# A change to a kernel

A Trainium2 kernel in raw Bass. Each change is traced through the code before it is run; then its result is given, and at the end why.

## The inputs

From the reference program:

~~~python
kernel_name = 'mk_seq_preln_d1_jaxref_r4_77cb8c'
_drawn_inputs = setup_inputs
def setup_inputs(seed: int=0):
    np.random.seed(seed)
    _w = jnp.asarray
    def _L0_attn_setup():
        import jax, jax.numpy as jnp
        import numpy as np
        BLOCK = 64
        EPS = 1e-06
        def _silu(x):
            return x * jax.nn.sigmoid(x)
        key = jax.random.key(seed)
        k1, k2, k3, k4 = jax.random.split(key, 4)
        embed_dim, hidden_dim = (512, 512)
        b, n, h = (2, 1024, 16)
        x = jax.random.normal(k1, (b, n, embed_dim), dtype=jnp.float32)
        slope_rate = jax.random.uniform(k2, (h, 1, 1), dtype=jnp.float32, minval=0.01, maxval=1.0)
        W_qkvu = jax.random.normal(k3, (4 * hidden_dim, embed_dim), dtype=jnp.float32) / np.sqrt(embed_dim)
        W_out = jax.random.normal(k4, (embed_dim, hidden_dim), dtype=jnp.float32) / np.sqrt(hidden_dim)
        return {'x': x, 'slope_rate': slope_rate, 'W_qkvu': W_qkvu, 'W_out': W_out}
    _L0_attn_in = _L0_attn_setup()
    def _L0_ffn_setup():
        import jax, jax.numpy as jnp
        import numpy as np
        HIDDEN = 512
        INTER = 1408
        B, S = (2, 512)
        def _ternary(key, shape):
            return jax.random.randint(key, shape, -1, 2).astype(jnp.float32)
        key = jax.random.key(seed)
        ks = jax.random.split(key, 7)
        x = jax.random.normal(ks[0], (B, S, HIDDEN), dtype=jnp.float32)
        gate_w = _ternary(ks[1], (INTER, HIDDEN))
        up_w = _ternary(ks[2], (INTER, HIDDEN))
        down_w = _ternary(ks[3], (HIDDEN, INTER))
        gate_s = jax.random.uniform(ks[4], (INTER,), minval=0.01, maxval=0.1, dtype=jnp.float32)
        up_s = jax.random.uniform(ks[5], (INTER,), minval=0.01, maxval=0.1, dtype=jnp.float32)
        down_s = jax.random.uniform(ks[6], (HIDDEN,), minval=0.01, maxval=0.1, dtype=jnp.float32)
        return {'x': x, 'gate_w': gate_w, 'up_w': up_w, 'down_w': down_w, 'gate_s': gate_s, 'up_s': up_s, 'down_s': down_s}
    _L0_ffn_in = _L0_ffn_setup()
    _d = {'L0_attn_x': _L0_attn_in['x'], 'L0_attn_slope_rate': _L0_attn_in['slope_rate'], 'L0_attn_W_qkvu': _L0_attn_in['W_qkvu'], 'L0_attn_W_out': _L0_attn_in['W_out'], 'L0_ffn_gate_w': _L0_ffn_in['gate_w'], 'L0_ffn_up_w': _L0_ffn_in['up_w'], 'L0_ffn_down_w': _L0_ffn_in['down_w'], 'L0_ffn_gate_s': _L0_ffn_in['gate_s'], 'L0_ffn_up_s': _L0_ffn_in['up_s'], 'L0_ffn_down_s': _L0_ffn_in['down_s']}
    _x0 = _d['L0_attn_x']
    _d['L0_attn_x'] = jax.random.normal(jax.random.fold_in(jax.random.key(seed), 1), (4, 1024, 512), dtype=_x0.dtype)
    del _x0
    return _d
def setup_inputs(seed=0):
    import zlib
    import numpy as np
    out = dict(_drawn_inputs(seed))
    spreads = {}
    factors = {}
    for name, (base, spread) in spreads.items():
        noise = np.random.default_rng([zlib.crc32(name.encode()), seed]).standard_normal(out[name].shape)
        drawn = base * np.exp(spread * noise) if base else spread * noise
        out[name] = jnp.asarray(drawn.astype(out[name].dtype))
    for name, factor in factors.items():
        out[name] = (out[name] * factor).astype(out[name].dtype)
    return out
~~~

## The kernel

This version passes the check below. Parts that the changes do not touch are left out, as marked.

~~~python
from contextlib import ExitStack
import concourse.bass as bass
from concourse import mybir
F32 = mybir.dt.float32
F16 = mybir.dt.float16
I32 = mybir.dt.int32
ALU = mybir.AluOpType
ACT = mybir.ActivationFunctionType
AX_X = mybir.AxisListType.X
P = 128
B, T, D = 4, 1024, 512
H, DH = 16, 32
HPG = P // DH
HG = H // HPG
DC = D // P
FF = 1408
FC = FF // P
C = 128
NC = T // C
TB = 2
GT = TB * C
NG = B * T // GT
LN_EPS, RMS_EPS = 1e-5, 1e-6
X_UP = 2.0 ** 10
W_UP = 2.0 ** 14
XW_DOWN = 1.0 / (X_UP * W_UP)
TINY = 2.0 ** -30
EXPONENT = 0x7F800000
MAGNITUDE = 0x7FFFFFFF
RSQRT_SEED = float(0x5F3759DF)
C_IDENT, C_BLOCK, C_REV, C_KEEP = 0, P, 2 * P, 2 * P + 1
N_CONST = C_KEEP + NG
S_REL, S_MASK, S_POS, S_HEAD = (i * P for i in range(4))
N_SETUP = 4 * P
RAW_RING = 8
RING = [("kt", 0, 0), ("down", 0, -1), ("ln1", 0, 1), ("ln1", 1, 1), ("st", 0, 0), ("kt", 1, 0),
        ("q", 0, 1), ("q", 1, 1), ("st", 1, 0), ("down", 1, -1), ("ms", 0, 0), ("k", 0, 1), ("k", 1, 1),
        ("wo", 0, 0), ("wo", 1, 0), ("v", 0, 1), ("v", 1, 1), ("u", 0, 1),
        ("ln2", 0, 0), ("ln2", 1, 0), ("u", 1, 1)] + [("gu", c, 0) for c in range(FC)]
PER = {"kt": 2, "down": 2, "st": 2, "ln1": 2, "ln2": 2, "q": 2, "k": 2, "ms": 1, "v": 2, "wo": 2, "u": 2, "gu": FC}
NBANK = 3
def build_program(nc, x, slope, w_qkvu, w_out, gate_w, up_w, down_w, gate_s, up_s, down_s, consts, setup_consts, out):
    with ExitStack() as ctx:
        def sb(name, shape, dt=F32):
            return ctx.enter_context(nc.sbuf_tensor(name, [P] + shape, dt))
        def sem(name):
            return ctx.enter_context(nc.semaphore(name))
# ... lines 48 to 63 left out
        slope_hg = sb("slope_hg", [HG])
        pw_q = sb("pw_q", [16])
        sc_qk = sb("sc_qk", [16])
        pw_g = sb("pw_g", [FC])
        pw_u = sb("pw_u", [FC])
        pw_o = sb("pw_o", [DC])
        pw_d = sb("pw_d", [DC])
        ffn_s = sb("ffn_s", [2, FC])
        down_sc = sb("down_sc", [DC])
        sc_gate = sb("sc_gate", [FC])
        sc_up = sb("sc_up", [FC])
        h_unit = sb("h_unit", [FC])
        small = sb("small", [8, FC])
        x_in = sb("x_in", [TB, D])
        x_res = sb("x_res", [TB, D])
        xn_t = [sb(f"xn_{s}", [DC, GT], F16) for s in ("hi", "lo")]
        g_t = [sb(f"g_{s}", [DC, GT], F16) for s in ("hi", "lo")]
        stats = sb("stats", [2, TB, 6])
        mv = sb("mv", [2, TB, 2])
        ln_y = sb("ln_y", [2, 4, TB])
        wait_slot = sb("wait_slot", [1])
        rms_tok = sb("rms_tok", [5, TB])
        h_row = sb("h_row", [FF])
        arena = sb("arena", [4 * HG * GT + HG * C + D + HPG * HG * C + HG * GT + FC * GT])
        at = [0]
# ... lines 89 to 109 left out
        o_t = carve([HG, GT])
# ... lines 111 to 115 left out
        silu_g = sb("silu_g", [2, GT])
        h32 = sb("h32", [2, GT])
        o_sq = probs[:, 0:2, :].rearrange("p a (h t) -> p (a h) t", h=2)
        rms = probs[:, 2:4, :].rearrange("p a (h t) -> p (a h) t", h=2)
# ... lines 120 to 125 left out
        main = [ctx.enter_context(nc.psum_tensor(f"main{i}", [P, 512], F32)) for i in range(NBANK)]
        sc_ps = [ctx.enter_context(nc.psum_tensor(f"scores{i}", [P, HG * C], F32)) for i in range(HPG)]
        o_ps = ctx.enter_context(nc.psum_tensor("o_ps", [P, HG * C], F32))
# ... lines 129 to 137 left out
        ln1_hi, ln2_hi, g_hi = sem("ln1_hi"), sem("ln2_hi"), sem("g_hi")
        ln_done = [sem("ln1_done"), sem("ln2_done")]
        ou_done, g_done, g_lo, rms_chain, g_chain = sem("ou_done"), sem("g_done"), sem("g_lo"), sem("rms_chain"), sem("g_chain")
        ln_chain = [sem("ln1_chain"), sem("ln2_chain")]
        st_chain, st_done, y_chain, d_chain = sem("st_chain"), sem("st_done"), sem("y_chain"), sem("d_chain")
        res_added, final = sem("res_added"), sem("final")
        silu_done, h32_done, h_hi, h_lo = sem("silu_done"), sem("h32_done"), sem("h_hi"), sem("h_lo")
        x_loaded, res_loaded, stored = sem("x_loaded"), sem("res_loaded"), sem("stored")
        c_loaded, small_loaded = sem("c_loaded"), sem("small_loaded")
        w_loaded = [sem(f"w_loaded{i}") for i in range(RAW_RING)]
        wd_loaded = [sem(f"wd_loaded{i}") for i in range(DC)]
        act_tables, sc_ready = sem("act_tables"), sem("sc_ready")
        s_chain, p_scaled, p_pe, p_hi, p_lo, p_inv = (sem(n) for n in
                                              ("s_chain", "p_scaled", "p_pe", "p_hi", "p_lo", "p_inv"))
        p_mult, tables_done, slopes_ready = sem("p_mult"), sem("tables_done"), sem("slopes_ready")
        s_pe, row_made, row_copied = sem("s_pe"), sem("row_made"), sem("row_copied")
        free_sem = dict(freed)
        free_sem["gu"] = h32_done
        def present(i, off, kind="body"):
            return not isinstance(i, int) or 0 <= i + off < NG
        def val(kind, i, off, idx):
            return (i + off) * PER[kind] + idx + 1
        def bank_free(eng, k, i):
            j, body = k, i
            for _ in range(2 * len(RING)):
                j -= 1
                if j < 0:
                    j, body = len(RING) - 1, body - 1
                kind, idx, off = RING[j]
                if isinstance(body, int) and body < -1:
                    return
                if j % NBANK == k % NBANK and present(body, off):
                    eng.wait_ge(free_sem[kind], val(kind, body, off, idx))
                    return
        def over(eng, body, last_off=1):
            body(-1)
            body(0)
            with eng.Fori(1, NG - last_off) as i:
                body(i)
            for i in range(NG - last_off, NG + 1):
                body(i)
        SOURCES = {"q": (w_qkvu, wq_t, pw_q, 16, 4), "g": (gate_w, wg_t, pw_g, FC, 4), "u": (up_w, wu_t, pw_u, FC, 4),
                   "o": (w_out, wo_t, pw_o, DC, 4), "d": (down_w, wd_t, pw_d, DC, 1)}
        ORDER = (("q", 0), ("q", 4), ("q", 8), ("q", 12), ("g", 0), ("g", 4), ("o", 0), ("g", 8),
                 ("u", 0), ("u", 4), ("u", 8)) + tuple(("d", t) for t in range(DC))
        GROUPS = [(n,) + SOURCES[n][0:3] + (t0, min(SOURCES[n][4], SOURCES[n][3] - t0)) for n, t0 in ORDER]
        FIRST = {n: [g[0] for g in GROUPS].index(n) for n in "qguod"}
        TILES_BEFORE = [sum(g[5] for g in GROUPS[:gi]) for gi in range(len(GROUPS) + 1)]
        SETS = [(gi, t, b0, min(4, (FC if g[0] == "d" else DC) - b0)) for gi, g in enumerate(GROUPS)
                for t in range(g[5]) for b0 in range(0, FC if g[0] == "d" else DC, 4)]
        SETS_BEFORE = [sum(1 for s in SETS if s[0] < gi) for gi in range(len(GROUPS) + 1)]
        TABLES = (("v", DC), ("u", DC), ("o", DC), ("h", FC), ("d", DC))
        ROUNDS = {n: sum(-(-m // 4) for _, m in TABLES[:t + 1]) for t, (n, _) in enumerate(TABLES)}
        def sets_of(gi):
            return range(SETS_BEFORE[gi], SETS_BEFORE[gi + 1])
        def raw_tile(gi, t):
            name, t0 = GROUPS[gi][0], GROUPS[gi][4]
            if name == "d":
                return (h_raw if t0 < 2 else probs_raw)[:, t0 % 2, :]
            return ring_raw[:, (TILES_BEFORE[gi] + t) % RAW_RING, :]
        def raw_loaded(eng, gi, t):
            name, t0 = GROUPS[gi][0], GROUPS[gi][4]
            n = TILES_BEFORE[gi] + t
            if name == "d":
                eng.wait_ge(wd_loaded[t0], 16)
            else:
                eng.wait_ge(w_loaded[n % RAW_RING], 16 * (n // RAW_RING + 1))
        def is_body(i, n):
            return isinstance(i, int) and i == n
# ... lines 207 to 210 left out
        def _(sp):
            sp.dma_start(x_in[:], x_v[:, :, 0, :]).then_inc(x_loaded, 16)
            def load_tile(n):
                gi = max(g for g in range(len(GROUPS)) if TILES_BEFORE[g] <= n)
                row = (GROUPS[gi][4] + n - TILES_BEFORE[gi]) * P
                sp.dma_start(ring_raw[:, n % RAW_RING, :], GROUPS[gi][1][row:row + P, :]).then_inc(w_loaded[n % RAW_RING], 16)
            for n in range(4):
                load_tile(n)
            sp.dma_start(cst[:], consts).then_inc(c_loaded, 16)
            sp.dma_start(slope_row[0:1, :], slope.rearrange("h a b -> (a b) h")).then_inc(c_loaded, 16)
            sp.dma_start(slope_hg[0:HPG, :], slope.rearrange("(g j) a b -> j (g a b)", j=HPG),
                         allow_slow_non_contiguous=True).then_inc(c_loaded, 16)
            sp.dma_start(scst, setup_consts).then_inc(c_loaded, 16)
            for n in range(4, RAW_RING):
                load_tile(n)
            sp.dma_start(ffn_s[:, 0, :], gate_s.rearrange("(c p) -> p c", p=P),
                         allow_slow_non_contiguous=True).then_inc(small_loaded, 16)
            sp.dma_start(ffn_s[:, 1, :], up_s.rearrange("(c p) -> p c", p=P),
                         allow_slow_non_contiguous=True).then_inc(small_loaded, 16)
            sp.dma_start(down_sc[:], down_s.rearrange("(c p) -> p c", p=P),
                         allow_slow_non_contiguous=True).then_inc(small_loaded, 16)
            sp.dma_start(x_res[:], x_v[:, :, 0, :]).then_inc(res_loaded, 16)
            for n in range(RAW_RING, TILES_BEFORE[FIRST["d"]]):
                sp.wait_ge(p_pe, n - RAW_RING + 1)
                load_tile(n)
            def load_down(t):
                sp.dma_start(raw_tile(FIRST["d"] + t, 0), down_w[t * P:(t + 1) * P, :]).then_inc(wd_loaded[t], 16)
            def body(i):
                if is_body(i, 0):
                    sp.wait_ge(p_pe, SETS_BEFORE[FIRST["d"]])
                    sp.wait_ge(tables_done, 1)
                    load_down(0)
                    load_down(1)
                if present(i, 2):
                    sp.wait_ge(pe["ln1"], TB * (i + 1) + TB)
                    sp.dma_start(x_in[:], x_v[:, :, i + 2, :]).then_inc(x_loaded, 16)
                if present(i, -1):
                    sp.wait_ge(final, TB * (i - 1) + TB)
                    sp.dma_start(out_v[:, :, i - 1, :], x2[:]).then_inc(stored, 16)
                if is_body(i, 0):
                    sp.wait_ge(g_lo, 1)
                    load_down(2)
                    load_down(3)
                if present(i, 1) and not is_body(i, -1):
                    sp.wait_ge(pe["ln2"], TB * i + TB)
                    sp.dma_start(x_res[:], x_v[:, :, i + 1, :]).then_inc(res_loaded, 16)
            over(sp, body, 2)
            sp.wait_ge(stored, 16 * NG)
        @block.tensor
        def _(te):
            te.wait_ge(c_loaded, 64)
            te.wait_ge(s_chain, 1)
            nc.tensor.matmul(o_ps[:, 0:H], ones[0:1, :], slope_row[0:1, :], start=True, stop=True)
            nc.tensor.matmul(o_ps[:, H:H + HG], scst[0:HPG, S_HEAD:S_HEAD + P], slope_hg[0:HPG, :],
                             start=True, stop=True, skip_group_check=True).then_inc(s_pe, 1)
            rounds = [0]
            def row_table(src, cols, banks=(o_ps,)):
                for n, c0 in enumerate(range(0, cols, 4)):
                    if len(banks) == 1 and rounds[0]:
                        te.wait_ge(row_copied, rounds[0])
                    for c in range(min(4, cols - c0)):
                        last = nc.tensor.matmul(banks[n][:, c * P:(c + 1) * P],
                                                src[:, c0 + c:c0 + c + 1].to_broadcast([P, P]), ident,
                                                start=True, stop=True, skip_group_check=True)
                    last.then_inc(row_made, 1)
                    rounds[0] += 1
            def transpose_rows(gi):
                for n in sets_of(gi):
                    _, t, b0, nb = SETS[n]
                    te.wait_ge(p_scaled, TILES_BEFORE[gi] + t + 1)
                    if n >= HPG:
                        te.wait_ge(p_lo, n - HPG + 1)
                    if n == SETS_BEFORE[FIRST["d"]]:
                        te.wait_ge(probs_done, TB)
                    for b in range(nb):
                        last = nc.tensor.transpose(sc_ps[n % HPG][:, b * P:(b + 1) * P],
                                                   raw_tile(gi, t)[:, (b0 + b) * P:(b0 + b + 1) * P], ident)
                    last.then_inc(p_pe, 1)
            def setup_before(k, i):
                kind, idx = RING[k][0:2]
                if is_body(i, -1) and idx == 0 and kind in ("q", "k", "v", "u"):
# ... lines 292 to 299 left out
                    if kind == "v":
                        te.wait_ge(p_inv, 4)
                        row_table(pw_q[:, 12:16], DC)
                    te.wait_ge(p_lo, SETS_BEFORE[g + 1])
# ... lines 304 to 312 left out
            TERMS = ((0, 0), (0, 1), (1, 0))
            def feature_major(ps, w, a, o0):
                for c in range(DC):
                    for n, (s, m) in enumerate(TERMS):
                        last = nc.tensor.matmul(ps, w[s][:, c, o0:o0 + P], a[m][:, c, :],
                                                start=(c == 0 and n == 0), stop=(c == DC - 1 and n == 2))
                return last
            def token_major(ps, a, b, w, o0, chunks):
                for c in range(chunks):
                    for n, (s, m) in enumerate(TERMS):
                        last = nc.tensor.matmul(ps, a[s][:, c, b * C:(b + 1) * C], w[m][:, c, o0:o0 + D],
                                                start=(c == 0 and n == 0), stop=(c == chunks - 1 and n == 2))
                return last
            def use(k, i):
# ... lines 327 to 333 left out
                if kind == "kt":
                    te.wait_ge(freed["k"], val("k", i, 0, 1))
                    for g in range(HG):
                        last = nc.tensor.transpose(ps[:, g * P:(g + 1) * P], k_t[:, g, tok], ident)
# ... lines 338 to 343 left out
                elif kind == "down":
                    te.wait_ge(h_lo, (i - 1) * FC + FC)
                    last = token_major(ps[:], h_t, idx, wd_t, 0, FC)
                elif kind == "st":
                    te.wait_ge(freed["kt"], val("kt", i, 0, idx))
                    for g in range(HG):
                        last = nc.tensor.matmul(ps[:, g * P:(g + 1) * P], k_dec[:, g * P:(g + 1) * P],
                                                v[:, idx, g * P:(g + 1) * P], start=True, stop=True,
                                                skip_group_check=True)
                elif kind in ("q", "k", "u"):
                    te.wait_ge(freed["ln1"], val("ln1", i, 1, 1))
                    base = {"q": 0, "k": D, "u": 3 * D}[kind] + idx * 2 * P
                    for half in range(2):
                        last = feature_major(ps[:, half * GT:(half + 1) * GT], wq_t, xn_t, base + half * P)
                elif kind == "v":
                    te.wait_ge(freed["ln1"], val("ln1", i, 1, 1))
                    last = token_major(ps[:], xn_t, idx, wq_t, 2 * D, DC)
                elif kind == "ms":
                    te.wait_ge(o_sq_sum, i + 1)
                    nc.tensor.matmul(ps[:, 0:GT], ones[:], rms[:, 0, :], start=True, stop=True)
                    for b in range(TB):
                        last = nc.tensor.matmul(ps[:, GT + b:GT + b + 1], rms[:, 0, b * C:(b + 1) * C], ones[:, 0:1],
                                                start=True, stop=True, skip_group_check=True)
                elif kind == "wo":
                    te.wait_ge(g_lo, i + 1)
                    last = token_major(ps[:], g_t, idx, wo_t, 0, DC)
                elif kind == "gu":
                    te.wait_ge(freed["ln2"], val("ln2", i, 0, 1))
                    feature_major(ps[:, 0:GT], wg_t, g_t, idx * P)
                    last = feature_major(ps[:, GT:2 * GT], wu_t, g_t, idx * P)
                last.then_inc(pe[kind], 1)
            def scores(b, i):
                if not present(i, 0):
                    return
                te.wait_ge(freed["q"], val("q", i, 0, 1))
                if b > 0 or not (isinstance(i, int) and i == 0):
                    te.wait_ge(probs_done, TB * i + b)
# ... lines 381 to 387 left out
            def outputs(b, i):
# ... lines 389 to 391 left out
                te.wait_ge(probs_done, TB * i + b + 1)
                te.wait_ge(freed["v"], val("v", i, 0, 1))
                if not (isinstance(i, int) and i == 0):
                    te.wait_ge(st_done, TB * (i - 1) + b + 1)
# ... lines 396 to 407 left out
            def body(i):
                for k, (kind, idx, off) in enumerate(RING):
                    if kind == "st":
                        outputs(idx, i)
                    use(k, i)
                    if kind == "kt":
                        scores(idx, i)
                    if k == 0 and is_body(i, 0):
                        te.wait_ge(row_copied, ROUNDS["h"])
                if is_body(i, -1):
                    for g in range(FIRST["g"] + 1, FIRST["d"]):
                        transpose_rows(g)
                        if g == FIRST["o"]:
                            te.wait_ge(p_inv, g + 1)
                            row_table(pw_o, DC)
                    te.wait_ge(sc_ready, 4)
                    te.wait_ge(row_copied, ROUNDS["o"])
                    te.wait_ge(freed["v"], TB)
                    te.wait_ge(freed["u"], 2)
                    row_table(h_unit, FC, (o_ps, main[1], main[2]))
                    te.wait_ge(p_lo, SETS_BEFORE[FIRST["d"]])
                if is_body(i, 0):
                    te.wait_ge(sc_ready, 5)
                    te.wait_ge(o_read, TB)
                    row_table(pw_d, DC)
                    te.wait_ge(row_copied, ROUNDS["d"])
                    te.wait_ge(p_lo, len(SETS))
            over(te, body)
        @block.scalar
        def _(act):
            def decay_tables(part):
                if part == 0:
                    act.wait_ge(slopes_ready, 1)
                for j in ((0, 1), (2, 3), ())[part]:
                    for g in range(HG):
                        h = g * HPG + j
                        nc.scalar.activation(decay[:, j, g, :], rel, ACT.Exp, scale=nslope[:, h:h + 1])
                if part == 2:
                    for g in range(HG):
                        nc.scalar.activation(q_decay[:, g, :], scst[:, S_POS:S_POS + P], ACT.Exp,
                                             scale=nslope[:, H + g:H + g + 1])
                    nc.scalar.activation(chunk_decay[:], nslope[:, H:H + HG], ACT.Exp, scale=float(C))
                    nc.scalar.activation(k_decay[:], nslope[:, 0:H], ACT.Exp,
                                         scale=cst[:, C_REV:C_REV + 1]).then_inc(act_tables, 1)
            rounds = [0]
            def copy_table(dst, cols, banks=(o_ps,), scale=1.0):
                for n, c0 in enumerate(range(0, cols, 4)):
                    m = min(4, cols - c0)
                    rounds[0] += 1
                    act.wait_ge(row_made, rounds[0])
                    nc.scalar.activation(dst[:, c0 * P:(c0 + m) * P], banks[n % len(banks)][:, 0:m * P], ACT.Copy,
                                         scale=scale).then_inc(row_copied, 1)
            def hi_parts(gi):
                _, _, dst, _, t0, _ = GROUPS[gi]
                for n in sets_of(gi):
                    _, t, b0, nb = SETS[n]
                    act.wait_ge(p_pe, n + 1)
                    o0 = (t0 + t) * P
                    nc.scalar.activation(dst[0][:, b0:b0 + nb, o0:o0 + P],
                                         sc_ps[n % HPG][:, 0:nb * P].rearrange("p (b o) -> p b o", b=nb),
                                         ACT.Copy, scale=W_UP).then_inc(p_hi, 1)
            def body(i):
                def product_silus(kind):
                    if not present(i, 1):
                        return
                    dst, base = (q_t, 0) if kind == "q" else (k_t, 4)
                    if is_body(i, -1):
                        if kind == "q":
                            hi_parts(0)
                        hi_parts(1 if kind == "q" else 2)
                        act.wait_ge(sc_ready, 1 if kind == "q" else 2)
                    for idx in range(2):
                        k = RING.index((kind, idx, 1))
                        act.wait_ge(pe[kind], val(kind, i, 1, idx))
                        if idx == 0 and not (isinstance(i, int) and i < 0):
                            act.wait_ge(pe_scores, TB * i + TB)
                            act.wait_ge(q_dec_done, TB * i + TB)
                        for half in range(2):
                            c = 2 * idx + half
                            last = nc.scalar.activation(dst[:, c, :], main[k % NBANK][:, half * GT:(half + 1) * GT],
                                                        ACT.Silu, scale=sc_qk[:, base + c:base + c + 1])
                        last.then_inc(freed[kind], 1)
                def output_out(b):
                    act.wait_ge(pe_o, TB * i + b + 1)
                    ops = o_ps[:].rearrange("p (g t) -> p g t", g=HG)
                    if b == 0 and not (isinstance(i, int) and i == 0):
                        act.wait_ge(g_lo, i)
                    nc.scalar.activation(o_t[:, :, b * C:(b + 1) * C], ops, ACT.Copy).then_inc(o_read, 1)
                if present(i, 1):
                    for t in range(TB):
                        act.wait_ge(pe["ln1"], val("ln1", i, 1, t))
                        if t == 0 and not (isinstance(i, int) and i < 0):
                            act.wait_ge(pe["u"], val("u", i, 0, 1))
                        k = RING.index(("ln1", t, 1))
                        nc.scalar.activation(xn_t[0][:, :, t * C:(t + 1) * C],
                                             main[k % NBANK][:].rearrange("p (c t) -> p c t", c=DC),
                                             ACT.Copy, scale=X_UP).then_inc(ln1_hi, 1)
                if present(i, 0):
                    output_out(0)
                product_silus("q")
                if present(i, 0):
                    output_out(1)
                    act.wait_ge(pe_o, TB * i + TB)
                    act.wait_ge(o_read, TB * i + TB)
                    nc.scalar.activation(o_sq, o_t, ACT.Square).then_inc(o_sq_done, 1)
                if present(i, 0):
                    act.wait_ge(g_done, i + 1)
                    if not (isinstance(i, int) and i == 0):
                        act.wait_ge(pe["gu"], val("gu", i, -1, FC - 1))
                    nc.scalar.activation(g_t[0][:], o_t, ACT.Copy).then_inc(g_hi, 1)
                product_silus("k")
                if is_body(i, 0):
                    hi_parts(FIRST["d"])
                if is_body(i, -1):
                    copy_table(v_row, DC)
                    hi_parts(3)
                    copy_table(u_row, DC)
                    hi_parts(4)
                def u_out(idx):
                    if not present(i, 1):
                        return
                    k = RING.index(("u", idx, 1))
                    act.wait_ge(pe["u"], val("u", i, 1, idx))
                    if idx == 0 and not (isinstance(i, int) and i < 0):
                        act.wait_ge(ou_done, i + 1)
                    nc.scalar.activation(u_t[:, 2 * idx:2 * idx + 2, :],
                                         main[k % NBANK][:].rearrange("p (h t) -> p h t", h=2),
                                         ACT.Copy, scale=XW_DOWN).then_inc(freed["u"], 1)
                u_out(0)
                if is_body(i, -1):
# ... lines 538 to 548 left out
                if present(i, 0):
                    for t in range(TB):
                        k = RING.index(("ln2", t, 0))
                        act.wait_ge(pe["ln2"], val("ln2", i, 0, t))
                        if t == 0:
                            act.wait_ge(pe["wo"], val("wo", i, 0, 1))
                        nc.scalar.activation(g_t[0][:, :, t * C:(t + 1) * C],
                                             main[k % NBANK][:].rearrange("p (c t) -> p c t", c=DC),
                                             ACT.Copy, scale=X_UP).then_inc(ln2_hi, 1)
                if not is_body(i, -1):
                    u_out(1)
                if present(i, 0):
                    if is_body(i, 0):
                        act.wait_ge(sc_ready, 4)
                    def hidden_hi(c):
                        act.wait_ge(h32_done, i * FC + c + 1)
                        if c == 0 and not (isinstance(i, int) and i == 0):
                            act.wait_ge(pe["down"], val("down", i, -1, 1))
                        nc.scalar.activation(h_t[0][:, c, :], h32[:, c % 2, :], ACT.Copy).then_inc(h_hi, 1)
                    for c in range(FC):
                        k = RING.index(("gu", c, 0))
                        act.wait_ge(pe["gu"], val("gu", i, 0, c))
                        nc.scalar.activation(silu_g[:, c % 2, :], main[k % NBANK][:, 0:GT], ACT.Silu,
                                             scale=sc_gate[:, c:c + 1]).then_inc(silu_done, 1)
                        if c >= 1:
                            hidden_hi(c - 1)
# ... lines 575 to 581 left out
        def _(dve):
            ts, tt, stt = nc.vector.tensor_scalar, nc.vector.tensor_tensor, nc.vector.scalar_tensor_tensor
            count = [0]
            def link(ins):
                count[0] += 1
                ins.then_inc(s_chain, 1)
                dve.wait_ge(s_chain, count[0])
            nc.vector.memset(state[:], 0.0)
            link(nc.vector.memset(ones[:], 1.0))
            def lo_parts(gi):
                _, _, dst, _, t0, _ = GROUPS[gi]
                for n in sets_of(gi):
                    _, t, b0, nb = SETS[n]
                    o0 = (t0 + t) * P
                    dve.wait_ge(p_hi, n + 1)
                    stt(dst[1][:, b0:b0 + nb, o0:o0 + P],
                        sc_ps[n % HPG][:, 0:nb * P].rearrange("p (b o) -> p b o", b=nb), W_UP,
                        dst[0][:, b0:b0 + nb, o0:o0 + P], ALU.mult, ALU.subtract).then_inc(p_lo, 1)
            def power_of_two(dst, src, inv):
                link(ts(dst, src, TINY, None, ALU.max))
                link(ts(dst.bitcast(I32), dst.bitcast(I32), EXPONENT, None, ALU.bitwise_and))
                return nc.vector.reciprocal(inv, dst)
            def row_scales(gi):
                name, _, _, pw, t0, tiles = GROUPS[gi]
                for t in range(tiles):
                    if name in "od":
                        dve.wait_ge(p_mult, t0 + t + 1 + (DC if name == "d" else 0))
                    else:
                        raw_loaded(dve, gi, t)
                    last = nc.vector.tensor_reduce(small[:, 3, t:t + 1], raw_tile(gi, t), axis=AX_X, op=ALU.max,
                                                   apply_absolute_value=True)
                link(last)
                if gi >= 2:
                    dve.wait_ge(p_scaled, TILES_BEFORE[gi - 1])
                power_of_two(pw[:, t0:t0 + tiles], small[:, 3, 0:tiles], small[:, 4 + gi % 2, 0:tiles]).then_inc(p_inv, 1)
            def decay_tables():
                dve.wait_ge(s_pe, 1)
                ts(nslope[:], o_ps[:, 0:H + HG], -1.0, None, ALU.mult).then_inc(slopes_ready, 1)
            def decay_mask():
                dve.wait_ge(act_tables, 1)
                tt(decay[:].rearrange("p j g m -> p (j g) m"), decay[:].rearrange("p j g m -> p (j g) m"),
                   mask.unsqueeze(1).to_broadcast([P, H, C]), ALU.mult).then_inc(tables_done, 1)
            def qkv_scales(g):
                ts(sc_qk[:, 4 * g:4 * g + 4], pw_q[:, 4 * g:4 * g + 4], XW_DOWN, None, ALU.mult).then_inc(sc_ready, 1)
            def ffn_scales():
                dve.wait_ge(small_loaded, 48)
                for s in range(2):
# ... lines 629 to 636 left out
                link(tt(small[:, 2, :], small[:, 2, :], small[:, 7, :], ALU.mult))
                stt(sc_up[:], small[:, 2, :], XW_DOWN * 2.0 ** -7, ffn_s[:, 1, :], ALU.mult, ALU.mult).then_inc(sc_ready, 1)
            class Chain:
                def __init__(self, s, n, per):
                    self.s, self.n, self.per, self.k = s, n, per, 0
                def __call__(self, ins):
                    self.k += 1
                    ins.then_inc(self.s, 1)
                    dve.wait_ge(self.s, self.n * self.per + self.k)
                def end(self):
                    assert self.k == self.per
            def rsqrt_guess(link, y, t, vv):
                link(ts(t.bitcast(I32), vv.bitcast(I32), 1, None, ALU.logical_shift_right))
                link(ts(y.bitcast(I32), t.bitcast(I32), -1.0, RSQRT_SEED, ALU.mult, ALU.add))
            def rsqrt_steps(link, y, y0, t, vv):
                for n in range(3):
                    before = y0 if n == 0 else y
                    link(tt(t, before, before, ALU.mult))
                    link(stt(t, t, -0.5, vv, ALU.mult, ALU.mult))
                    link(stt(y, t, 1.5, before, ALU.add, ALU.mult))
            def layer_norm(which, src, dst, n, last):
                link = Chain(ln_chain[which], n, 14)
                st, m = stats[:, which], mv[:, which]
                link(last)
                nc.vector.memset(wait_slot[:], 0.0)
                for b in range(TB):
                    last = nc.vector.bn_aggr(m[:, b, :], st[:, b, :])
# ... lines 664 to 669 left out
                for b in range(TB):
                    ts(dst[:, b, :], src[:, b, :], m[:, b, 0:1], y[:, b:b + 1],
                       ALU.subtract, ALU.mult).then_inc(ln_done[which], 1)
            def k_decayed(b, i):
                k = RING.index(("kt", b, 0))
                dve.wait_ge(pe["kt"], val("kt", i, 0, b))
                if b > 0 or not (isinstance(i, int) and i == 0):
                    dve.wait_ge(pe["st"], TB * i + b)
                tt(k_dec.rearrange("p (h d) -> p h d", h=H), main[k % NBANK][:].rearrange("p (h d) -> p h d", h=H),
                   k_decay[:].unsqueeze(2).to_broadcast([P, H, DH]), ALU.mult).then_inc(freed["kt"], 1)
            def q_decayed(b, i):
                dve.wait_ge(freed["q"], val("q", i, 0, 1))
                if b > 0 or not (isinstance(i, int) and i == 0):
                    dve.wait_ge(pe_o, TB * i + b)
                tt(q_dec, q_t[:, :, b * C:(b + 1) * C], q_decay[:], ALU.mult).then_inc(q_dec_done, 1)
            def weigh(b, i):
                dve.wait_ge(pe_scores, TB * i + b + 1)
                if not (isinstance(i, int) and i == 0) or b > 0:
                    dve.wait_ge(pe_o, TB * i + b)
                for j in range(HPG):
                    last = tt(probs[:, j, :], sc_ps[j][:], decay[:, j].rearrange("p g m -> p (g m)"), ALU.mult)
                last.then_inc(probs_done, 1)
# ... lines 692 to 706 left out
            def down_out(b, i):
                if not present(i, -1):
                    return
                k = RING.index(("down", b, -1))
                n = TB * (i - 1) + b
                dve.wait_ge(pe["down"], n + 1)
                if b == 0:
                    dve.wait_ge(res_added, TB * i)
                elif present(i, 0):
                    dve.wait_ge(st_done, TB * i + TB)
                else:
                    dve.wait_ge(final, n)
                tt(y_tmp[:], main[k % NBANK][:], d_row[:], ALU.mult).then_inc(freed["down"], 1)
            def down_added(b, i):
                if not present(i, -1):
                    return
                n = TB * (i - 1) + b
                dve.wait_ge(freed["down"], n + 1)
                tt(x2[:, b, :], x2[:, b, :], y_tmp[:], ALU.add).then_inc(final, 1)
            def token_parts(kind, dst, hi, i, off, t):
                k = RING.index((kind, t, off))
                dve.wait_ge(hi, val(kind, i, off, t))
                stt(dst[1][:, :, t * C:(t + 1) * C], main[k % NBANK][:].rearrange("p (c t) -> p c t", c=DC), X_UP,
                    dst[0][:, :, t * C:(t + 1) * C], ALU.mult, ALU.subtract).then_inc(freed[kind], 1)
            def v_out(idx, i):
                if not present(i, 1):
                    return
                k = RING.index(("v", idx, 1))
                dve.wait_ge(pe["v"], val("v", i, 1, idx))
                if idx == 0 and not (isinstance(i, int) and i < 0):
                    dve.wait_ge(pe["st"], TB * i + TB)
                if is_body(i, -1):
                    dve.wait_ge(row_copied, ROUNDS["v"])
                tt(v[:, idx, :], main[k % NBANK][:], v_row[:], ALU.mult).then_inc(freed["v"], 1)
            def body(i):
                if present(i, 0):
# ... lines 743 to 776 left out
                if present(i, 0):
                    new_state(1, i)
                    dve.wait_ge(o_sq_done, i + 1)
                    nc.vector.tensor_reduce(rms[:, 0, :], o_sq.rearrange("p h t -> p t h"), axis=AX_X,
                                            op=ALU.add).then_inc(o_sq_sum, 1)
                    dve.wait_ge(freed["u"], val("u", i, 0, 1))
                    dve.wait_ge(o_read, TB * i + TB)
                    tt(o_t, o_t, u_t, ALU.mult).then_inc(ou_done, 1)
                    if is_body(i, 0):
                        row_scales(FIRST["d"])
                    step = Chain(g_chain, i, 2)
                    dve.wait_ge(pe["ms"], i + 1)
                    k = RING.index(("ms", 0, 0))
                    ts(rms[:, 1, :], main[k % NBANK][:, 0:GT], 1.0 / D, RMS_EPS, ALU.mult, ALU.add)
                    ts(rms_tok[:, 0, :], main[k % NBANK][:, GT:GT + TB], 1.0 / D, RMS_EPS,
                       ALU.mult, ALU.add).then_inc(freed["ms"], 1)
                    dve.wait_ge(freed["ms"], i + 1)
                    rsqrt_guess(step, rms[:, 3, :], rms[:, 2, :], rms[:, 1, :])
                    step.end()
                down_out(1, i)
                if present(i, 0):
                    dve.wait_ge(ou_done, i + 1)
                    tt(o_t, o_t, rms[:, 3, :].unsqueeze(1).to_broadcast([P, HG, GT]), ALU.mult).then_inc(g_done, 1)
                down_added(1, i)
                if present(i, 0):
                    dve.wait_ge(g_hi, i + 1)
                    tt(g_t[1][:], o_t, g_t[0][:], ALU.subtract).then_inc(g_lo, 1)
                    step = Chain(rms_chain, i, 13)
                    vv, t, y, y0, f = (rms_tok[:, r, :] for r in range(5))
                    rsqrt_guess(step, y0, t, vv)
                    rsqrt_steps(step, y, y0, t, vv)
                    step(nc.vector.reciprocal(y0, y0))
                    step(tt(f, y, y0, ALU.mult))
                    step.end()
                    if is_body(i, 0):
                        row_scales(FIRST["d"] + 1)
                        lo_parts(FIRST["d"])
                    dve.wait_ge(res_loaded, 16 * i + 16)
                    if not is_body(i, 0):
                        dve.wait_ge(stored, 16 * i)
                    for b in range(TB):
                        k = RING.index(("wo", b, 0))
                        dve.wait_ge(pe["wo"], val("wo", i, 0, b))
                        if b == 0 and present(i, -1):
                            dve.wait_ge(final, TB * (i - 1) + TB)
                        elif b == 0:
                            dve.wait_ge(st_done, TB * i + TB)
                        else:
                            dve.wait_ge(res_added, TB * i + b)
                        tt(y_tmp[:], main[k % NBANK][:], o_row[:], ALU.mult).then_inc(freed["wo"], 1)
                        dve.wait_ge(freed["wo"], val("wo", i, 0, b))
                        stt(x2[:, b, :], y_tmp[:], f[:, b:b + 1], x_res[:, b, :], ALU.mult, ALU.add).then_inc(res_added, 1)
                        dve.wait_ge(res_added, TB * i + b + 1)
                        last = nc.vector.bn_stats(stats[:, 1, b, :], x2[:, b, :])
# ... lines 831 to 843 left out
                if present(i, 0):
                    for t in range(TB):
                        token_parts("ln2", g_t, ln2_hi, i, 0, t)
                    def hidden_lo(c):
                        dve.wait_ge(h_hi, i * FC + c + 1)
                        tt(h_t[1][:, c, :], h32[:, c % 2, :], h_t[0][:, c, :], ALU.subtract).then_inc(h_lo, 1)
                    for c in range(FC):
                        k = RING.index(("gu", c, 0))
                        dve.wait_ge(silu_done, i * FC + c + 1)
                        if c >= 2 or not is_body(i, 0):
                            dve.wait_ge(h_lo, i * FC + max(c - 1, 0))
                        stt(h32[:, c % 2, :], main[k % NBANK][:, GT:2 * GT], sc_up[:, c:c + 1],
                            silu_g[:, c % 2, :], ALU.mult, ALU.mult).then_inc(h32_done, 1)
                        if c >= 1:
                            hidden_lo(c - 1)
# ... lines 859 to 873 left out
            def column_scales(gi):
                name, tiles = GROUPS[gi][0], GROUPS[gi][5]
                pool.wait_ge(row_copied, ROUNDS["u" if name == "o" else "h"])
                for t in range(tiles):
                    raw_loaded(pool, gi, t)
                    nc.gpsimd.tensor_tensor(raw_tile(gi, t), raw_tile(gi, t), u_row if name == "o" else h_row[:],
                                            ALU.mult).then_inc(p_mult, 1)
# ... lines 881 to 889 left out
NAMES = {"L0_attn_x": "x", "L0_attn_slope_rate": "slope", "L0_attn_W_qkvu": "w_qkvu", "L0_attn_W_out": "w_out",
         "L0_ffn_gate_w": "gate_w", "L0_ffn_up_w": "up_w", "L0_ffn_down_w": "down_w",
         "L0_ffn_gate_s": "gate_s", "L0_ffn_up_s": "up_s", "L0_ffn_down_s": "down_s"}
def kernel(**inputs):
# ... lines 894 to 913 left out
    aps = {n: nc.dram_tensor(n, a.shape, mybir.dt.from_np(a.dtype), kind="ExternalInput").ap()
           for n, a in arrays.items()}
    out = nc.dram_tensor("out", (B, T, D), F32, kind="ExternalOutput").ap()
# ... lines 917 to 921 left out
~~~

## The check

Each version is built for the chip and then run in the instruction-level simulator with its race detector on. The run must end, and the outputs must be finite and agree with the reference within bounds. A version can fail by a data race, a semaphore race, a deadlock, NaN or inf, wrong values, a read of memory that it has not written, or a refusal by the build. The simulator fills memory that was never written with NaN and refuses most reads of bytes that still belong to an earlier tile.

## Change 1, to the kernel above

~~~diff
--- before.py
+++ after.py
@@ -24,9 +24,12 @@
 X_UP = 2.0 ** 10
 W_UP = 2.0 ** 14
 XW_DOWN = 1.0 / (X_UP * W_UP)
+NORM_DOWN = 2.0 ** -16
 TINY = 2.0 ** -30
 EXPONENT = 0x7F800000
 MAGNITUDE = 0x7FFFFFFF
+ROOT_BITS = float((127 << 22) + (16 << 23))
+TINY_BITS = float((127 - 30) << 23)
 RSQRT_SEED = float(0x5F3759DF)
 C_IDENT, C_BLOCK, C_REV, C_KEEP = 0, P, 2 * P, 2 * P + 1
 N_CONST = C_KEEP + NG
@@ -73,7 +76,7 @@
         sc_gate = sb("sc_gate", [FC])
         sc_up = sb("sc_up", [FC])
         h_unit = sb("h_unit", [FC])
-        small = sb("small", [8, FC])
+        small = sb("small", [9, FC])
         x_in = sb("x_in", [TB, D])
         x_res = sb("x_res", [TB, D])
         xn_t = [sb(f"xn_{s}", [DC, GT], F16) for s in ("hi", "lo")]
@@ -150,6 +153,7 @@
         s_chain, p_scaled, p_pe, p_hi, p_lo, p_inv = (sem(n) for n in
                                               ("s_chain", "p_scaled", "p_pe", "p_hi", "p_lo", "p_inv"))
         p_mult, tables_done, slopes_ready = sem("p_mult"), sem("tables_done"), sem("slopes_ready")
+        p_norm = sem("p_norm")
         s_pe, row_made, row_copied = sem("s_pe"), sem("row_made"), sem("row_copied")
         free_sem = dict(freed)
         free_sem["gu"] = h32_done
@@ -188,6 +192,7 @@
         SETS_BEFORE = [sum(1 for s in SETS if s[0] < gi) for gi in range(len(GROUPS) + 1)]
         TABLES = (("v", DC), ("u", DC), ("o", DC), ("h", FC), ("d", DC))
         ROUNDS = {n: sum(-(-m // 4) for _, m in TABLES[:t + 1]) for t, (n, _) in enumerate(TABLES)}
+        SUMS = (3, 8)
         def sets_of(gi):
             return range(SETS_BEFORE[gi], SETS_BEFORE[gi + 1])
         def raw_tile(gi, t):
@@ -248,7 +253,7 @@
                     sp.wait_ge(final, TB * (i - 1) + TB)
                     sp.dma_start(out_v[:, :, i - 1, :], x2[:]).then_inc(stored, 16)
                 if is_body(i, 0):
-                    sp.wait_ge(g_lo, 1)
+                    sp.wait_ge(g_lo, TB)
                     load_down(2)
                     load_down(3)
                 if present(i, 1) and not is_body(i, -1):
@@ -365,7 +370,7 @@
                         last = nc.tensor.matmul(ps[:, GT + b:GT + b + 1], rms[:, 0, b * C:(b + 1) * C], ones[:, 0:1],
                                                 start=True, stop=True, skip_group_check=True)
                 elif kind == "wo":
-                    te.wait_ge(g_lo, i + 1)
+                    te.wait_ge(g_lo, TB * i + idx + 1)
                     last = token_major(ps[:], g_t, idx, wo_t, 0, DC)
                 elif kind == "gu":
                     te.wait_ge(freed["ln2"], val("ln2", i, 0, 1))
@@ -457,15 +462,34 @@
                     act.wait_ge(row_made, rounds[0])
                     nc.scalar.activation(dst[:, c0 * P:(c0 + m) * P], banks[n % len(banks)][:, 0:m * P], ACT.Copy,
                                          scale=scale).then_inc(row_copied, 1)
+            def norm(gi, t):
+                n = TILES_BEFORE[gi] + t
+                if GROUPS[gi][0] == "o":
+                    act.wait_ge(p_mult, t + 1)
+                else:
+                    raw_loaded(act, gi, t)
+                if gi >= 2 and t == 0:
+                    act.wait_ge(p_inv, gi - 1)
+                if n:
+                    act.wait_ge(p_norm, n)
+                nc.scalar.activation(silu_g[:].rearrange("p a b -> p (a b)"), raw_tile(gi, t), ACT.Square, scale=NORM_DOWN,
+                                     accum_out=small[:, SUMS[gi % 2], t:t + 1]).then_inc(p_norm, 1)
             def hi_parts(gi):
                 _, _, dst, _, t0, _ = GROUPS[gi]
+                norms = GROUPS[gi + 1][5] if gi + 1 < FIRST["d"] else 0
                 for n in sets_of(gi):
                     _, t, b0, nb = SETS[n]
+                    if t < norms:
+                        norm(gi + 1, t)
                     act.wait_ge(p_pe, n + 1)
                     o0 = (t0 + t) * P
                     nc.scalar.activation(dst[0][:, b0:b0 + nb, o0:o0 + P],
                                          sc_ps[n % HPG][:, 0:nb * P].rearrange("p (b o) -> p b o", b=nb),
                                          ACT.Copy, scale=W_UP).then_inc(p_hi, 1)
+                for t in range(GROUPS[gi][5], norms):
+                    norm(gi + 1, t)
+            for t in range(GROUPS[0][5]):
+                norm(0, t)
             def body(i):
                 def product_silus(kind):
                     if not present(i, 1):
@@ -491,7 +515,7 @@
                     act.wait_ge(pe_o, TB * i + b + 1)
                     ops = o_ps[:].rearrange("p (g t) -> p g t", g=HG)
                     if b == 0 and not (isinstance(i, int) and i == 0):
-                        act.wait_ge(g_lo, i)
+                        act.wait_ge(g_lo, TB * i)
                     nc.scalar.activation(o_t[:, :, b * C:(b + 1) * C], ops, ACT.Copy).then_inc(o_read, 1)
                 if present(i, 1):
                     for t in range(TB):
@@ -511,10 +535,12 @@
                     act.wait_ge(o_read, TB * i + TB)
                     nc.scalar.activation(o_sq, o_t, ACT.Square).then_inc(o_sq_done, 1)
                 if present(i, 0):
-                    act.wait_ge(g_done, i + 1)
-                    if not (isinstance(i, int) and i == 0):
-                        act.wait_ge(pe["gu"], val("gu", i, -1, FC - 1))
-                    nc.scalar.activation(g_t[0][:], o_t, ACT.Copy).then_inc(g_hi, 1)
+                    for b in range(TB):
+                        tok = slice(b * C, (b + 1) * C)
+                        act.wait_ge(g_done, TB * i + b + 1)
+                        if b == 0 and not (isinstance(i, int) and i == 0):
+                            act.wait_ge(pe["gu"], val("gu", i, -1, FC - 1))
+                        nc.scalar.activation(g_t[0][:, :, tok], o_t[:, :, tok], ACT.Copy).then_inc(g_hi, 1)
                 product_silus("k")
                 if is_body(i, 0):
                     hi_parts(FIRST["d"])
@@ -603,17 +629,21 @@
                 return nc.vector.reciprocal(inv, dst)
             def row_scales(gi):
                 name, _, _, pw, t0, tiles = GROUPS[gi]
-                for t in range(tiles):
-                    if name in "od":
-                        dve.wait_ge(p_mult, t0 + t + 1 + (DC if name == "d" else 0))
-                    else:
-                        raw_loaded(dve, gi, t)
-                    last = nc.vector.tensor_reduce(small[:, 3, t:t + 1], raw_tile(gi, t), axis=AX_X, op=ALU.max,
-                                                   apply_absolute_value=True)
-                link(last)
+                scale, inv = pw[:, t0:t0 + tiles], small[:, 4 + gi % 2, 0:tiles]
                 if gi >= 2:
                     dve.wait_ge(p_scaled, TILES_BEFORE[gi - 1])
-                power_of_two(pw[:, t0:t0 + tiles], small[:, 3, 0:tiles], small[:, 4 + gi % 2, 0:tiles]).then_inc(p_inv, 1)
+                if name == "d":
+                    dve.wait_ge(p_mult, DC + t0 + 1)
+                    link(nc.vector.tensor_reduce(small[:, 3, 0:1], raw_tile(gi, 0), axis=AX_X, op=ALU.max,
+                                                 apply_absolute_value=True))
+                    power_of_two(scale, small[:, 3, 0:1], inv).then_inc(p_inv, 1)
+                    return
+                dve.wait_ge(p_norm, TILES_BEFORE[gi] + tiles)
+                bits = scale.bitcast(I32)
+                link(ts(bits, small[:, SUMS[gi % 2], 0:tiles].bitcast(I32), 1, None, ALU.logical_shift_right))
+                link(ts(bits, bits, ROOT_BITS, TINY_BITS, ALU.add, ALU.max))
+                link(ts(bits, bits, EXPONENT, None, ALU.bitwise_and))
+                nc.vector.reciprocal(inv, scale).then_inc(p_inv, 1)
             def decay_tables():
                 dve.wait_ge(s_pe, 1)
                 ts(nslope[:], o_ps[:, 0:H + HG], -1.0, None, ALU.mult).then_inc(slopes_ready, 1)
@@ -796,11 +826,16 @@
                 down_out(1, i)
                 if present(i, 0):
                     dve.wait_ge(ou_done, i + 1)
-                    tt(o_t, o_t, rms[:, 3, :].unsqueeze(1).to_broadcast([P, HG, GT]), ALU.mult).then_inc(g_done, 1)
+                    for b in range(TB):
+                        tok = slice(b * C, (b + 1) * C)
+                        tt(o_t[:, :, tok], o_t[:, :, tok], rms[:, 3, tok].unsqueeze(1).to_broadcast([P, HG, C]),
+                           ALU.mult).then_inc(g_done, 1)
                 down_added(1, i)
                 if present(i, 0):
-                    dve.wait_ge(g_hi, i + 1)
-                    tt(g_t[1][:], o_t, g_t[0][:], ALU.subtract).then_inc(g_lo, 1)
+                    for b in range(TB):
+                        tok = slice(b * C, (b + 1) * C)
+                        dve.wait_ge(g_hi, TB * i + b + 1)
+                        tt(g_t[1][:, :, tok], o_t[:, :, tok], g_t[0][:, :, tok], ALU.subtract).then_inc(g_lo, 1)
                     step = Chain(rms_chain, i, 13)
                     vv, t, y, y0, f = (rms_tok[:, r, :] for r in range(5))
                     rsqrt_guess(step, y0, t, vv)
~~~

### Trace

1. Hunks in order.
 - Constants `NORM_DOWN`, `ROOT_BITS` and `TINY_BITS` are added.
 - `small` grows from 8 to 9 rows (44 bytes per partition). Semaphore `p_norm` and `SUMS = (3, 8)` are new.
 - SP's wait before `load_down(2)` goes from `g_lo` 1 to TB=2. PE's `wo` wait becomes `TB*i+idx+1`.
 - ACT gains `norm`, which squares a raw tile into `silu_g` with a row sum in `small`. It is called inside `hi_parts` for the next group, and up front for group 0.
 - ACT's `output_out` waits for `g_lo >= TB*i`. The `g_hi` copy is split by token half.
 - DVE's `row_scales` takes its scale from the sum's bits, and keeps max reduction for "d". The `g_done` and `g_lo` operations are split in two.

2. Group numbers. q = 0..3, g = 4,5, o = 6, g8 = 7 (3 tiles), u = 8,9,10 (the last has 3 tiles), d = 11..14. `TILES_BEFORE[11]` = 16+8+4+3+4+4+3 = 42. Each non-down tile has DC=4 blocks, hence one set per tile, so `if t < norms` runs once per tile.

3. Operands of `norm`. `silu_g` is [P,2,256], flattened to 512 columns, and the raw tile has 512 columns. Both are SBUF fp32. `accum_out` is a [P,1] column. The ScalarE page of the Trainium skill gives func(scale*in+bias) with an accumulator output, so Square of x*2^-16 with a sum is legal. Each call writes its own column t before DVE reads it.

4. Does the scratch `silu_g` race with itself? `if n: act.wait_ge(p_norm, n)` orders consecutive norms; one engine supplies every increment. The first real Silu into it waits for `pe["gu"]` in body 0, after weights whose scales needed `dve.wait_ge(p_norm, TILES_BEFORE[gi] + tiles)`. That closes the reuse.

5. Can `small` row 3 or 8 be overwritten while DVE reads it? `norm(gi)` with gi>=2 waits for `p_inv >= gi-1`, meaning `row_scales(0..gi-2)` are complete. For gi=2 that is 1, for gi=6 it is 5, for gi=10 it is 9. The same-parity predecessor is gi-2, whose shift is linked before its reciprocal. Group 10 uses row 3. Down group 11 then reuses row 3 from DVE, which has already waited for `p_norm` 42. Safe among printed lines; `ffn_scales` is partly left out, showing rows 2 and 7 only.

6. Raw tile bytes. For q, g and u, `raw_loaded(act, gi, t)` precedes the read. For o, `act.wait_ge(p_mult, t + 1)` follows Pool's in-place column multiply. Pool's row scaling (left out) consumes the inverse signalled by `p_inv`, which follows all the group's norms. The reload in SP waits for `p_pe` of tile n-8, later still. The waits removed from DVE are thus replaced by `p_norm`.

7. Inverse row `small[:, 4 + gi % 2]`: the wait `p_scaled >= TILES_BEFORE[gi-1]` stays before the reciprocal, merely earlier. For group 11 it is 39, for group 12 it is 42. Both waits were required before `p_inv` in the old form too, so no new cycle arises.

8. Do the bits give the right scale? For norm 1, the sum is 2^-32, bits 95<<23. Shifted: 95<<22. Adding 127<<22 gives 111<<23, adding 16<<23 gives 127<<23, which is 1.0. ROOT_BITS = 666894336 is exact in fp32. DVE's fp32 arithmetic rounds integers above 2^24 to at most 64 units, harmless below the exponent mask except at a boundary, where either power is a valid scale. A zero sum is lifted by the max to 2^-30.

9. Can fp16 overflow? The bit root lies at or above the true root (1+m/2 against sqrt(1+m)), so the norm is below about twice the masked scale. Then max/scale times 2^14 stays near or under 2^15, below fp16's maximum. For ternary rows norm is about 18, scale 16, entries 1/16*2^14 = 1024, fine. Random rows come out about three bits smaller, which hi plus lo covers. Consumers read the same `pw_*` values (`qkv_scales`, `row_table`), so the unit cancels. In `h`, gate and up units may rise by 16 each; any such shrink by 256 leaves fp16 pairs enough resolution, though the exact formula is left out.

10. Deadlock, first trips. `norm(0,0..3)` needs only the first four loads. In body -1, `hi_parts(0)` runs norm(1,t) ahead of each `p_pe` wait; norm(1,3) needs `p_pe` 3, and sets 0..3 need no `p_lo`. `norm(2,3)` loads tile 11, needing `p_pe` 4, and follows set 6, needing `p_lo` 3. No cycle there.

11. Middle: `norm(6,t)` sits in `hi_parts(5)` and needs `p_mult`, which needs `row_copied` 2. `copy_table(u_row)` is issued before `hi_parts(4)`, so it precedes. Tile 27 needs `p_pe` 20, finishing group 4. The v and u tables need `p_inv` through 4, hence norm(3), which is in `hi_parts(2)` before `copy_table(v_row)`. Fine.

12. Last: `hi_parts(7)` has three sets and norm(8) four tiles; the trailing loop runs norm(8,3). Tile 34 needs `p_pe` 27, satisfied by group 6. `hi_parts(10)` computes norms = 0 because 11 is not below `FIRST["d"]`. The count ends at 42.

13. One open order: ACT waits for `pe["ln1"]` before `hi_parts(0)`. If DVE issued `row_scales(1)` ahead of the first layer norm, `p_norm` 8 would never arrive. Those DVE calls are left out, so this stays a possibility, not a finding.

14. Split g path. For i=0, ACT copies half 0 after `g_done` 1 and half 1 after 2; DVE multiplies disjoint halves. DVE subtracts after `g_hi` 1, 2. PE wo idx 0 reads tokens 0..127 of both parts after `g_lo` 1, idx 1 after 2. For i=3 these are 7 and 8. ACT's half-1 write is disjoint from PE's half-0 reads.

15. Reuse: the next `o_t` write waits for `g_lo >= TB*i`, both halves done. The previous gu readers of `g_t` are covered by the b==0 wait on `pe["gu"]`, and half 1 and the lo writes inherit it. ln2 overwrites after both wo uses. `load_down(2)` overlays probs after `g_lo` 2, which follows both reads of `rms[:, 3]` through `g_done` and `g_hi`.

16. Weighing: no printed line fails. The riskiest new access is ACT's accumulator write into rows 3 and 8, closed by `act.wait_ge(p_inv, gi - 1)`. The residual risk is the unseen DVE order of step 13. The forecast is a pass.

Verdict before the run: it passes the check (chance of passing: 80 in 100).

### Result

The version passed the check.

## Why change 1 passed

A near version deadlocked:

~~~text
DeadlockException: Deadlock detected!
simulate(): machine quiescent with 26 timeline(s) still parked — deadlock:
  core 0 I-132: parked on SemWait { wait: SyncWait { sync_type: semaphore, id: 174, ant_name: Some("p_pe"), wait_mode: sem_ge_imm, wait_value: Some(32), wait_reg: None }, receive_overhead_ns: 0 }
  core 0 I-2968: parked on SemWait { wait: SyncWait { sync_type: semaphore, id: 181, ant_name: Some("p_norm"), wait_mode: sem_ge_imm, wait_value: Some(35), wait_reg: None }, receive_overhead_ns: 8 }
[cut]
~~~

From that version to this one:

~~~diff
--- before.py
+++ after.py
@@ -477,7 +477,8 @@
             def hi_parts(gi):
                 _, _, dst, _, t0, _ = GROUPS[gi]
+                norms = GROUPS[gi + 1][5] if gi + 1 < FIRST["d"] else 0
                 for n in sets_of(gi):
                     _, t, b0, nb = SETS[n]
-                    if gi + 1 < FIRST["d"] and t < GROUPS[gi + 1][5]:
+                    if t < norms:
                         norm(gi + 1, t)
                     act.wait_ge(p_pe, n + 1)
@@ -486,4 +487,6 @@
                                          sc_ps[n % HPG][:, 0:nb * P].rearrange("p (b o) -> p b o", b=nb),
                                          ACT.Copy, scale=W_UP).then_inc(p_hi, 1)
+                for t in range(GROUPS[gi][5], norms):
+                    norm(gi + 1, t)
             for t in range(GROUPS[0][5]):
                 norm(0, t)
~~~

It could most easily have broken where a group has fewer tiles than the next. Group 7 ("g", 8) has 3 tiles, group 8 ("u", 0) has 4, and the norms for group 8 are issued inside `hi_parts(7)`. DVE's `dve.wait_ge(p_norm, TILES_BEFORE[gi] + tiles)` asks for 31 + 4 = 35. The line that keeps it right is `for t in range(GROUPS[gi][5], norms):` with `norm(gi + 1, t)`, which issues norm(8, 3) and brings `p_norm` to 35.

The near version lacked that loop. Three sets gave norm(8, 0..2), so `p_norm` stopped at 34. The message shows I-2968 parked on `p_norm` 35. That value fits DVE's wait for group 8 and also ACT's `act.wait_ge(p_norm, n)` in norm(9, 0); which one it is the message does not say. Without group 8's `p_inv`, tile 31 is not scaled or transposed, and `p_pe` stays at 31. I-132, parked on `p_pe` 32, is likely SP's load of tile 39 (39 - 8 + 1 = 32).

The rule comes from the code: a semaphore wait needs issued increments that add up to at least its value. Only the 3-to-4 step falls short; 4-to-4 and 4-to-3 do not.

On a chip. No chip run of this version is shown, and a pass in the simulator leaves that open.

The trace in hindsight. Step 12 decided it: three sets in `hi_parts(7)`, four norms, and the trailing loop supplies norm(8, 3), so the count reaches 42. The recounts hold: `TILES_BEFORE` 31, 35, 39, 42; `p_pe` 27 for tile 34; ROOT_BITS 666894336; `g_lo` 7 and 8 for i = 3. Step 13 left DVE's call order open because those lines are left out; the pass settles that no deadlock arises there in the simulator. Steps 5, 6 and 9 also lean on left-out code (`ffn_scales`, Pool's row scaling, the unit formula); the pass supports them for this check's inputs.

To carry over. When work for the next group is interleaved into the loop over the current group, compare every neighbouring pair of group sizes and count the increments issued against the consumer's wait, above all where a short group precedes a longer one.
